# A change to a kernel

A Trainium2 kernel in Tile. Each change is traced through the code before it is run; then its result is given, and at the end why.

## The inputs

From the reference program:

~~~python
kernel_name = 'mk_xattn_ffn_d2_seqx_r4_1a9d7b'
~~~

The reference program's inputs, by name, type and shape:

~~~text
x: float32 [4, 512, 512]
ctx_1024: float32 [4, 512, 256]
L0_xattn_in_proj_w: float32 [512, 256]
L0_xattn_conv_w: float32 [512, 4]
L0_xattn_conv_b: float32 [512]
L0_xattn_x_proj_w: float32 [48, 512]
L0_xattn_dt_proj_w: float32 [512, 16]
L0_xattn_dt_proj_b: float32 [512]
L0_xattn_A_log: float32 [512, 16]
L0_xattn_D: float32 [512]
L0_ffn_gate_weight: float32 [64, 512]
L0_ffn_gate_up_proj: float32 [64, 384, 512]
L0_ffn_down_proj: float32 [64, 512, 192]
L0_ffn_similarity: float32 [64, 64]
L1_xattn_Wq: float32 [512, 2048]
L1_xattn_Wk: float32 [256, 2048]
L1_xattn_Wv: float32 [256, 2048]
L1_xattn_Wo: float32 [2048, 512]
L1_xattn_gq: float32 [128]
L1_xattn_gk: float32 [128]
L1_ffn_w1: float32 [2048, 512]
L1_ffn_w2: float32 [512, 2048]
~~~

## The kernel

This version passes the check below. Parts that the changes do not touch are left out, as marked.

~~~python
from contextlib import ExitStack
import concourse.bass as bass
import concourse.tile as tile
from concourse import mybir
from concourse._compat import with_exitstack
from concourse.masks import make_identity
F32 = mybir.dt.float32
F16 = mybir.dt.float16
BF16 = mybir.dt.bfloat16
I16 = mybir.dt.int16
I32 = mybir.dt.int32
U32 = mybir.dt.uint32
AF = mybir.ActivationFunctionType
ALU = mybir.AluOpType
AX = mybir.AxisListType
PSUM = bass.MemoryType.PSUM
DRAM = bass.MemoryType.DRAM
P = 128
B, S, DM = 4, 512, 512
NT = B * S // P
NC = DM // P
CTX = 256
EPS = 1e-5
DS, DC, DR = 16, 4, 16
NG = 4
# ... lines 26 to 37 stand in the diff
DH = 2048
RESET = 1e30
MAGIC = 12582912.0
class Common:
    def __init__(self, tc, pool):
        nc = tc.nc
        self.tc, self.nc, self.pool = tc, nc, pool
        self.ident = pool.tile([P, P], F32, name="ident")
        make_identity(nc, self.ident)
        self.ones = pool.tile([P, P], F32, name="ones")
        nc.vector.memset(self.ones, 1.0)
        self.half = pool.tile([P, 1], F32, name="mhalf")
        nc.vector.memset(self.half, -0.5)
    def gains(self, w):
        nc, pool = self.nc, self.pool
        g = pool.tile([HD, 2], F32, name="gains")
        nc.scalar.dma_start(g[:, 0:1], w["gq"])
        nc.scalar.dma_start(g[:, 1:2], w["gk"])
        self.gkq = pool.tile([HD, 1], F32, name="gkq")
        nc.gpsimd.tensor_tensor(self.gkq, g[:, 0:1], g[:, 1:2], ALU.mult)
        nc.gpsimd.tensor_scalar(self.gkq, self.gkq, HD ** -0.5, None, ALU.mult)
def rsqrt(nc, pool, out, v, tag):
    shape = list(out.shape)
    r = pool.tile(shape, F32, name=f"rs_r_{tag}", tag=f"rs_r_{tag}")
    t = pool.tile(shape, F32, name=f"rs_t_{tag}", tag=f"rs_t_{tag}")
    nc.scalar.activation(t, v, AF.Sqrt)
    nc.vector.reciprocal(r, t)
    nc.vector.tensor_tensor(t, r, r, ALU.mult)
    nc.vector.tensor_tensor(t, t, v, ALU.mult)
    nc.vector.tensor_scalar(t, t, -0.5, 1.5, ALU.mult, ALU.add)
    nc.vector.tensor_tensor(out, r, t, ALU.mult)
def layernorm_stats(nc, pool, xs, tag):
    n = len(xs)
    mv = pool.tile([P, n, 2], F32, name=f"mv_{tag}", tag=f"mv_{tag}")
    for i, x in enumerate(xs):
        st = pool.tile([P, 6], F32, name=f"st_{tag}", tag=f"st_{tag}")
        nc.vector.bn_stats(st, x)
        nc.vector.bn_aggr(mv[:, i, :], st)
    ve = pool.tile([P, n], F32, name=f"ve_{tag}", tag=f"ve_{tag}")
    nc.vector.tensor_scalar(ve, mv[:, :, 1], EPS, None, ALU.add)
    rstd = pool.tile([P, n], F32, name=f"rstd_{tag}", tag=f"rstd_{tag}")
    rsqrt(nc, pool, rstd, ve, tag)
    return mv, rstd
class Plan:
    def __init__(self):
        self.steps, self.count, self.now = [], 0, 0
    def at(self, time, f, *a):
        self.steps.append((time, self.count, f, a))
        self.count += 1
    def run(self):
        while self.steps:
            step = min(self.steps, key=lambda x: x[:2])
            self.steps.remove(step)
            self.now, _, f, a = step
            f(*a)
class Gate:
    W = E + SEL
    def __init__(self, cm, x_all, w, dr, const, work, row, psum):
        self.cm, self.x_all, self.dr = cm, x_all, dr
        self.work, self.row, self.psum = work, row, psum
        nc = self.nc = cm.nc
        self.gwT = const.tile([P, NC, E], F32, name="gwT")
        nc.sync.dma_start(self.gwT, w["gate_wT"].rearrange("(c p) e -> p c e", p=P))
        self.four = const.tile([P, TOPK], F32, name="four")
        nc.vector.memset(self.four, 2.0)
        self.s = {}
    def stats(self, t):
        nc = self.nc
        sts = self.work.tile([P, 6], F32, name="g_st")
        nc.vector.bn_stats(sts, self.x_all[:, t, :])
        mv = self.work.tile([P, 2], F32, name="g_mv")
        nc.vector.bn_aggr(mv, sts)
        ve = self.work.tile([P, 1], F32, name="g_ve")
        nc.gpsimd.tensor_scalar(ve, mv[:, 1:2], EPS, None, ALU.add)
        rstd = self.work.tile([P, 1], F32, name="g_rstd")
        nc.gpsimd.tensor_tensor(rstd, ve, self.cm.half, ALU.pow)
        self.s[t] = mv, rstd
    def norm(self, t):
        nc = self.nc
        mv, rstd = self.s[t]
# ... lines 118 to 125 left out
    def logits(self, t):
        nc = self.nc
        xT = self.row("xT").rearrange("p (c t) -> p c t", c=NC)
        nc.scalar.copy(xT, self.s[t])
# ... lines 130 to 132 left out
    def exps(self, t):
# ... lines 134 to 137 left out
        z = self.s[t] = self.work.tile([P, 3, self.W], F32, name="g_z")
        nc.gpsimd.memset(z[:, 0, E:], 2.0)
        nc.scalar.activation(z[:, 0, 0:E], pl, AF.Exp, bias=nmx)
    def top(self, t):
        nc = self.nc
        z = self.s.pop(t)
        top = self.work.tile([P, TOPK], F32, name="g_top")
# ... lines 145 to 153 left out
def ssm_phase(ctx, cm, x_all, w, kv, dr):
    tc, nc = cm.tc, cm.nc
    pool = {n: ctx.enter_context(tc.tile_pool(name=f"a_p{n}", bufs=n)) for n in (1, 2, 3, 4, 5, 6)}
    cp = ctx.enter_context(tc.tile_pool(name="a_const", bufs=1))
# ... lines 158 to 160 left out
    py = ctx.enter_context(tc.tile_pool(name="a_py", bufs=1, space=PSUM))
# ... lines 162 to 168 left out
    winT = pool[4].tile([P, KC, DM], F32, name="winT", tag="bb")
# ... lines 170 to 178 left out
    for at, rows_ in ((slice(0, DR), slice(0, DR)), (slice(R // 2, R), slice(DR, DR + 2 * DS))):
        nc.scalar.dma_start(xpT[:, :, at],
                            w["x_proj_wT"][:, rows_].rearrange("(c p) k -> p c k", p=P))
    dtT = cp.tile([DR + 1, DM], F32, name="dtT")
# ... lines 183 to 186 left out
    half = cp.tile([P, NC], F32, name="half")
    nc.vector.memset(half, -0.5)
    cm.gains(w)
    bc_dram = dp.tile([B, R // 2, S], F32, name="bc_dram")
    wcv_dram = dp.tile([P, KC, DC, DM], F32, name="wcv_dram")
# ... lines 192 to 202 left out
    def load_wcv(b, c):
        t = pool[2].tile([P, KC, DC, P], F32, name="wcvc")
        nc.sync.dma_start(t, wcv_dram[:, :, :, c * P:(c + 1) * P])
        st[b]["w"].append(t)
    def conv(b, c, parts):
        s = st[b]
        if 0 in parts:
            s["pin"] = ps.tile([P, S], F32, name="pin")
        for i in parts:
# ... lines 212 to 214 left out
    def take_conv(b, c):
        u = pool[6].tile([P, S], F32, name="u")
        nc.scalar.activation(u, st[b]["pin"], AF.Identity, bias=vecs["conv_b"][:, c:c + 1])
        st[b]["u"].append(u)
    def conv_0(c):
# ... lines 220 to 226 left out
        nc.scalar.copy(xin[:, DC - 1:], pin)
# ... lines 228 to 234 left out
        s["u"].append(u)
    def fold():
        cw = pool[4].tile([P, DC, DM], F32, name="cw", tag="cb")
        nc.sync.dma_start(cw, w["conv_wT"].unsqueeze(0).to_broadcast([P, DC, DM]))
        for k, tag in enumerate(("bb", "cb")):
            t = pool[4].tile([P, DC, DM], F32, name=f"wcv{k}", tag=tag)
            nc.gpsimd.tensor_tensor(t, winT[:, k:k + 1, :].to_broadcast([P, DC, DM]), cw,
# ... lines 242 to 250 left out
    def norm(b):
# ... lines 252 to 255 left out
        nc.gpsimd.tensor_tensor(s["rstd"], ve, half, ALU.pow)
# ... lines 257 to 259 left out
    def silu_gz(b):
        s = st[b]
        for c in range(NC):
# ... lines 263 to 265 left out
            s["gz"].append(gz)
# ... lines 267 to 274 left out
    def rows(b, g):
        for name, row in (("bb", g * NG), ("cb", DS + g * NG)):
# ... lines 277 to 279 left out
            st[b][name].append(t)
# ... lines 281 to 295 left out
    def steps_b(b, c):
# ... lines 297 to 305 left out
        s["delta"].append(delta)
        s["du"].append(du)
    VT = H // HG * (S // P)
    pvs, wvs = {}, {}
    def load_wv(n):
        g = n // (S // P) % (H // HG)
        cols = slice(g * HG * HD, (g + 1) * HG * HD)
        wvs[n // (S // P)] = t = pool[2].tile([P, KC, HG * HD], F32, name="Wv")
        nc.sync.dma_start(t, w["Wv"][:, cols].rearrange("(k p) e -> p k e", p=P))
    def values(b, n, Wv):
        g, kc = divmod(n, S // P)
        pv = pvs[b, n] = ps.tile([P, HG * HD], F32, name="pv")
        at = slice(DC - 1 + kc * P, DC - 1 + (kc + 1) * P)
# ... lines 319 to 321 left out
    def take_values(b, n):
        g, kc = divmod(n, S // P)
        v = pool[1].tile([P, HG * HD], F32, name="v")
        nc.scalar.copy(v, pvs.pop((b, n)))
        nc.sync.dma_start(kv["v"][b, g, :, kc, :], v)
    seq = [(b, c, i) for b in range(B) for c in range(NC) for i in range(NP)]
# ... lines 328 to 354 left out
    def turn_onto(yT, t, first, last):
        for lc in range(NC):
            nc.tensor.matmul(yT[:, lc, :], t[:, lc * P:(lc + 1) * P], cm.ident,
                             is_transpose=True, start=first and lc == 0, stop=last,
                             skip_group_check=True)
# ... lines 360 to 379 left out
    def take_gate(b, c):
        s = st[b]
        s["gzT"] = pool[1].tile([P, NC, P], F32, name="gzT")
        nc.scalar.copy(s["gzT"], s["pgz"])
# ... lines 384 to 388 left out
    def ahead(b, s):
# ... lines 390 to 412 left out
        if s == 20 and b + 1 < B:
            start(b + 1)
        if s == 20 and b + 1 == B:
            load_ctx(0, again=True)
        if s in (26, 28, 30, 31):
            rows(b, (26, 28, 30, 31).index(s))
# ... lines 419 to 424 left out
    def key_steps(b, s, ends):
        if 1 <= b < B - 1:
            for j, at in enumerate((3, 6, 11, 14)):
# ... lines 428 to 437 left out
        if b == B - 2 and ends and s in (18, 22):
            h = s - 18
            keys.load(h, h + HG, pool[2], "wcvc")
        if b == B - 1:
# ... lines 442 to 465 left out
    for g in range(DS // NG):
        rows(0, g)
    for b in range(1, B):
# ... lines 469 to 481 left out
    for q, (b, c, i) in enumerate(seq):
# ... lines 483 to 501 left out
        if b + 1 < B:
# ... lines 503 to 507 left out
        if q % 2:
            values((b + 1) % B, q % SL // 2, wvs[q // 8])
        elif q > 0:
            take_values(*last)
        last = (b + 1) % B, q % SL // 2
# ... lines 513 to 519 left out
    result(B - 1, NC - 1)
# ... lines 521 to 523 left out
def moe_phase(ctx, cm, x_all, w, kv, dr, out):
    tc, nc = cm.tc, cm.nc
    keep = ctx.enter_context(tc.tile_pool(name="b_keep", bufs=1))
    dp = ctx.enter_context(tc.tile_pool(name="b_dram", bufs=1, space=DRAM))
    y_dram = dp.tile([ROWS[E], DM], F32, name="y_dram")
    z_dram = dp.tile([NOV * P, DM], F32, name="z_dram")
    r = dict(wk=keep.tile([P, NT, TOPK], F32, name="wk"),
             pos=keep.tile([P, NT, TOPK], I32, name="pos"),
# ... lines 532 to 534 left out
             room=keep.tile([E, 1], F32, name="room"),
             many=keep.tile([1, 1], I32, name="many"))
    tern = Ternary(cm, keep, w)
    with ExitStack() as es:
        more = es.enter_context(tc.tile_pool(name="b_more", bufs=1))
# ... lines 540 to 545 left out
        many = nc.values_load(r["many"][0:1, 0:1], min_val=0, max_val=NOV)
        with tc.If(many > 0):
            rest(cm, x_all, w, dr["xn"], z_dram, r, many)
    with tc.manual_schedule():
        attend(cm, x_all, w, kv, y_dram, r["wk"], r["pos"], tern, out)
@with_exitstack
def combine(ctx, cm, x_all, y_dram, wk, pos):
    gp = ctx.enter_context(cm.tc.tile_pool(name="b_comb", bufs=8))
    for t in range(NT):
        for k in range(TOPK):
            combine_slot(cm, gp, x_all, y_dram, wk, pos, t, k)
def combine_slot(cm, pool, x_all, y_dram, wk, pos, t, k):
    nc = cm.nc
    yg = gather(nc, pool, "yg", DM, y_dram[:, :], pos[:, t, k:k + 1])
# ... lines 560 to 562 left out
def route(ctx, cm, x_all, w, kv, dr, r, more, keys, ex):
    tc, nc = cm.tc, cm.nc
    cp = ctx.enter_context(tc.tile_pool(name="r_const", bufs=1))
# ... lines 566 to 568 left out
    vec, gp, act, pe = nc.vector, nc.gpsimd, nc.scalar, nc.tensor
    plan = Plan()
    LOW, SL = 11, TOPK
# ... lines 572 to 575 left out
    def iota(shape, name, pattern, mult=0, dtype=I32):
# ... lines 577 to 579 left out
    def cast(t, name, dtype=F32):
        f = c[name] = cp.tile(list(t.shape), dtype, name=name)
        act.copy(f, t)
# ... lines 583 to 591 left out
    def made(name, shape, pattern, mult=0, dtype=F32):
# ... lines 593 to 599 left out
    def lanes():
        c["lanes"] = cp.tile([E, P], F16, name="lanes")
        act.copy(c["lanes"], c["lane"][0:E, :].to_broadcast([E, P]))
# ... lines 603 to 614 left out
    router = Gate(cm, x_all, w, dr, cp, p2, lambda n: p2.tile([P, DM], F32, name=f"g_{n}"),
# ... lines 616 to 618 left out
    def mask(t):
        z = router.top(t)
        vec.tensor_scalar(m48[:, t], z[:, 1:, 0:E], 0.0, None, ALU.is_lt)
# ... lines 622 to 630 left out
    def take_mask(h):
        act.copy(mT[:, h * HALF:(h + 1) * HALF, :], c["mT", h])
    def mapping():
# ... lines 634 to 657 left out
        vec.tensor_scalar(mapc, prim_c, 0.5, None, ALU.is_lt)
# ... lines 659 to 673 left out
    def ranks(h):
# ... lines 675 to 677 left out
        pe.matmul(pr.rearrange(f), c["onesb"], c["bias"].rearrange(f), start=True, stop=False,
                  skip_group_check=True)
        pe.matmul(pr.rearrange(f), c["before"], ch.rearrange(f), start=False, stop=False,
                  skip_group_check=True)
        for t in range((h + 1) * HALF - 1):
            n = min(HALF, (h + 1) * HALF - 1 - t)
            pe.matmul(pr[:, HALF - n:, :], c["ones"], bmid(chosen[:, t, :], n), start=False,
                      stop=t == (h + 1) * HALF - 2, skip_group_check=True)
    codes = r["codes"] = more.tile([P, NT, E], F32, name="codes")
    top = r["top"] = more.tile([P, NT, TOPK], F32, name="slot_codes")
    def code(h):
        at = slice(h * HALF, (h + 1) * HALF)
# ... lines 690 to 693 left out
    col = cp.tile([P, NT, TOPK], I16, name="slot_col")
    lin = cp.tile([P, NT, TOPK], I16, name="slot_lin")
    def decode(h):
        at = slice(h * HALF, (h + 1) * HALF)
        v = p2.tile([P, HALF, TOPK], I32, name="v")
        vec.tensor_scalar(v, top[:, at, :], -1.0, None, ALU.add)
        for out, op, by in ((col, ALU.arith_shift_right, 7), (lin, ALU.bitwise_and, P - 1)):
            t = p2.tile([P, HALF, TOPK], I32, name="v2")
# ... lines 702 to 723 left out
    def places():
# ... lines 725 to 729 left out
        vec.tensor_scalar(key, cnt, float(E), c["lane"][0:E, :], ALU.mult, ALU.subtract)
        ks = cp.tile([E, E], F32, name="keys")
        vec.scalar_tensor_tensor(ks, c["tot"], float(E), c["e"][0:E, :], ALU.mult, ALU.subtract)
        vec.tensor_scalar(ks, ks, key, None, ALU.is_gt)
        place = r["place"] = more.tile([E, 1], F32, name="place")
        vec.tensor_reduce(place, ks, AX.X, ALU.add)
        c["at"] = cp.tile([E, E], F16, name="at")
        vec.tensor_scalar(c["at"], c["e"][0:E, :], place, None, ALU.is_equal)
    def weight_rows():
        pp = small_psum([P, E])
        pe.matmul(pp, c["lanes"], c["at"], start=True, stop=True)
        rows = cp.tile([P, E], F32, name="rows")
        vec.tensor_scalar(rows, pp, float(P), c["lane"], ALU.mult, ALU.add)
        vec.tensor_copy(r["widx"], rows)
    def to_places():
        ls = cp.tile([P, 3, E], F16, name="ls")
        act.copy(ls, c["list"].rearrange("p (a e) -> p a e", a=3))
# ... lines 747 to 750 left out
        act.copy(lT, pl)
# ... lines 752 to 756 left out
    for t in range(NT):
        for name, d in zip(Gate.STEPS, (0, 2, 2.7, 3.8, 5.5, 7.2)):
# ... lines 759 to 774 left out
    plan.at(U + 5, places)
# ... lines 776 to 783 left out
class Keys:
    KC = CTX // P
    KB = S // P
    def __init__(self, cm, w, kv, small, row, psum, ctx, direct=None):
        self.cm, self.nc, self.w, self.kv = cm, cm.nc, w, kv
        self.small, self.row, self.psum, self.ctx, self.direct = small, row, psum, ctx, direct
        self.wk = {}
        self.pk = self.sq = self.pss = None
    def load(self, h0, h1, pool, tag):
        t = pool.tile([P, self.KC, (h1 - h0) * HD], F32, name="k_w", tag=tag)
        for h in range(h0, h1, HG):
            cols = slice(h * HD, min(h + HG, h1) * HD)
# ... lines 796 to 800 left out
        ctx, at = self.ctx(b)
# ... lines 802 to 812 left out
        self.nc.scalar.activation(sq, pk, AF.Square)
        self.nc.scalar.activation(kT, pk, AF.Copy, scale=self.cm.gkq)
        self.nc.sync.dma_start(self.kv["k"][b, h], kT)
        self.pk, self.sq = None, (b * H + h, sq)
    def squares(self):
        if self.sq is None:
            return
        i, sq = self.sq
        pss = self.psum([P, self.KB], "kpss")
        for j in range(self.KB):
            self.nc.tensor.matmul(pss[:, j:j + 1], sq[:, j * P:(j + 1) * P], self.cm.ones[:, 0:1],
                                  start=True, stop=True)
        self.sq, self.pss = None, (i, pss)
    def take(self):
        if self.pss is None:
            return
        i, pss = self.pss
        if self.direct is None:
            ms = self.small.tile([P, self.KB], F32, name="k_ms")
        else:
            ms, self.direct = self.direct[:, 0:self.KB], self.direct[:, self.KB:]
        self.nc.scalar.activation(ms, pss, AF.Copy, bias=EPS, scale=1.0 / HD)
        if self.direct is None:
            self.nc.sync.dma_start(self.kv["ms"][:, i * self.KB:(i + 1) * self.KB], ms)
        self.pss = None
def gather(nc, pool, name, width, table, index):
    n = index.shape[0]
    t = pool.tile([P, width], F32, name=name)
    nc.gpsimd.indirect_dma_start(out=t[0:n, :], out_offset=None, in_=table,
                                 in_offset=bass.IndirectOffsetOnAxis(ap=index, axis=0))
    return t
class Expert:
    def __init__(self, cm, wp, sp, yp, ps, pg, po, w, xn_dram):
        self.cm, self.nc = cm, cm.nc
        self.wp, self.sp, self.yp, self.ps, self.pg, self.po = wp, sp, yp, ps, pg, po
        self.w, self.xn_dram = w, xn_dram
    def load(self, widx, toks):
        s = {}
        self.load_rows(s, toks)
        self.load_weights(s, widx)
        return s
    def load_rows(self, s, toks):
        s["n"] = [t.shape[0] for t in toks]
        s["xg"] = [gather(self.nc, self.wp, f"xg{min(j, 1)}", DM, self.xn_dram[:, :], t)
                   for j, t in enumerate(toks)]
    def load_weights(self, s, widx):
        nc = self.nc
        s["wg"] = gather(nc, self.wp, "wg", NC * 2 * FI, self.w["gate_up"], widx).rearrange(
            "p (c f) -> p c f", c=NC)
        s["wd"] = gather(nc, self.wp, "wd", 2 * DM, self.w["down"], widx).rearrange(
            "p (j h) -> p j h", j=2)
    def turn_x(self, s, j):
        nc = self.nc
        if j >= len(s["n"]):
            return
        if j == 0:
            s["xT"] = self.sp.tile([P, NC, 3 * P], F32, name="xT")
        n = s["n"][j]
        pt = self.ps.tile([P, NC, P], F32, name="pt")
        for c in range(NC):
            nc.tensor.transpose(pt[:, c, 0:n], s["xg"][j][0:n, c * P:(c + 1) * P],
                                self.cm.ident[0:n, 0:n])
        out = s["xT"][:, :, j * P:j * P + n]
        (nc.vector.tensor_copy if j == 1 else nc.scalar.copy)(out, pt[:, :, 0:n])
    def gate_up(self, s, m):
        nc, n = self.nc, sum(s["n"])
        if m == 0:
            s["pg"] = []
            s["sg"] = self.sp.tile([P, 2, 3 * P], F32, name="sg")
            s["h"] = self.sp.tile([P, 2, 3 * P], F32, name="h")
        pgs, sg, h = s["pg"], s["sg"], s["h"]
        pg = self.pg.tile([P, 3 * P], F32, name="pg")
        for c in range(NC):
            nc.tensor.matmul(pg[:, 0:n], s["wg"][:, c, m * P:(m + 1) * P], s["xT"][:, c, 0:n],
                             start=c == 0, stop=c == NC - 1)
        pgs.append(pg)
        if m == 0:
            nc.scalar.activation(sg[:, 0, 0:n], pg[:, 0:n], AF.Silu)
        elif m == 1:
            nc.scalar.activation(sg[FL:, 1, 0:n], pg[0:FL, 0:n], AF.Silu)
# ... lines 893 to 916 stand in the diff
        self.st = [{} for _ in range(E)]
        self.ex = Expert(cm, wp, None, None, None, None, None, w, dr["xn"])
    def load_weights(self, i):
        if i < E:
            self.ex.load_weights(self.st[i], self.r["widx"][:, i:i + 1])
    def load_rows(self, i):
        if i < E:
            self.ex.load_rows(self.st[i], [
                self.r["tok"][0:min(P, ROOM[i] - j * P), j, i:i + 1]
                for j in range(BASE[i + 1] - BASE[i])])
    def run(self, tern, more, keys, kv):
        with ExitStack() as es:
            self.run_in(es, tern, more, keys, kv)
    def run_in(self, ctx, tern, more, keys, kv):
        cm, ex, st = self.cm, self.ex, self.st
        tc = cm.tc
        ex.sp = ctx.enter_context(tc.tile_pool(name="e_s", bufs=2))
        ex.yp = ctx.enter_context(tc.tile_pool(name="e_y", bufs=3))
        ex.ps = ctx.enter_context(tc.tile_pool(name="e_ps", bufs=2, space=PSUM))
        ex.pg = ctx.enter_context(tc.tile_pool(name="e_pg", bufs=3, space=PSUM))
        ex.po = ctx.enter_context(tc.tile_pool(name="e_po", bufs=3, space=PSUM))
        tp = ctx.enter_context(tc.tile_pool(name="e_t", bufs=2))
        kp = ctx.enter_context(tc.tile_pool(name="e_k", bufs=1))
        key_list = key_tasks(keys, self.w, kp, ex.ps)
        slots, norms = slot_tasks(cm, self.dr, kv, self.r, more, ex.ps)
        tasks = slots + tern.tasks(tp, ex.ps) + norms
        many = len(tasks)
        done = 0
        self.load_rows(0)
        self.load_rows(1)
        for i in range(E + 2):
            self.load_rows(i + 2)
            self.load_weights(i + 2)
            keys.take()
            for m in range(3):
                if 1 <= i <= E:
                    ex.gate_up(st[i - 1], m)
                if i < E:
                    ex.turn_x(st[i], m)
            if i >= 2 and key_list:
                key_list.pop(0)()
            if i >= 2:
                ends = list(range(ROWS[i - 2], ROWS[i - 1], P)) + [ROWS[i - 1]]
                ex.down(st[i - 2], [self.y_dram[r0:r1, :] for r0, r1 in zip(ends, ends[1:])])
                while tasks and done < (i - 1) * many / E:
                    tasks.pop(0)()
                    done += 1
            keys.squares()
        assert not tasks and not key_list
def key_tasks(keys, w, pool, ps):
    nc = keys.nc
    left = [(1, h) for h in range(H)] + [(b, h) for b in (2, 3) for h in range(HG, 2 * HG)]
    ctx = {}
    keys.row = lambda n: pool.tile([P, S], F32, name=f"k_{n}")
    keys.psum = lambda shape, name: ps.tile(shape, F32, name=name, tag="pt")
    keys.ctx = lambda b: (ctx[b], 0)
    def load(b0, h0, b, h):
        if b != b0:
            t = ctx[b] = pool.tile([P, CTX // P, S], F32, name="k_ctx")
            nc.sync.dma_start(t, w["ctxT"][:, b * S:(b + 1) * S].rearrange("(k p) s -> p k s",
                                                                           p=P))
        if h // HG != h0 // HG:
            keys.load(h // HG * HG, (h // HG + 1) * HG, pool, "k_w")
    def task(n):
        keys.task(*left[n])
        keys.evict()
        if n + 1 < len(left):
            load(*left[n], *left[n + 1])
    load(-1, -1, *left[0])
    return [lambda n=n: task(n) for n in range(len(left))]
def slot_tasks(cm, dr, kv, r, pool, ps):
    nc = cm.nc
    vec, gp, act, pe = nc.vector, nc.gpsimd, nc.scalar, nc.tensor
    c = {}
    codes, chosen = r["codes"], r["chosen"]
    wt = r["weights"] = pool.tile([P, NT, E], F32, name="wt")
# ... lines 993 to 1018 stand in the diff
        vec.tensor_copy(e, i)
        c["limit"] = pool.tile([E, 1], F32, name="s_limit")
        vec.tensor_tensor(c["limit"], room, e, ALU.add)
        vec.tensor_tensor(first, first, e, ALU.subtract)
    def many():
        pp = ps.tile([1, 1], F32, name="pmany", tag="pt")
        pe.matmul(pp, r["nov"], cm.ones[0:E, 0:1], start=True, stop=True)
        vec.tensor_copy(r["many"], pp)
    def row(name):
        d = pool.tile([E, E], F32, name="s_diag")
        vec.tensor_scalar(d, cm.ident[0:E, 0:E], c[name], None, ALU.mult)
        pp = ps.tile([P, E], F32, name="prow", tag="pt")
        pe.matmul(pp, cm.ones[0:E, :], d, start=True, stop=True)
        c[name] = pool.tile([P, E], F32, name=f"s_{name}_row")
        vec.tensor_copy(c[name], pp)
    def load():
        nc.sync.dma_start(wt, dr["z"][:, :, 0, 0:E].rearrange("t p e -> p t e"))
    def weigh(n):
        if n == 0:
            vec.tensor_tensor(wt, wt, r["m48"][:, :, 0, :], ALU.mult)
        elif n == 1:
            s = pool.tile([P, NT], F32, name="s_sum")
            vec.tensor_reduce(s, wt, AX.X, ALU.add)
            vec.tensor_scalar(s, s, 1e-12, None, ALU.max)
            vec.reciprocal(s, s)
            vec.tensor_tensor(wt, wt, s.unsqueeze(2).to_broadcast([P, NT, E]), ALU.mult)
    def remap(q):
        at = slice(q * NC, (q + 1) * NC)
        pt = ps.tile([E, NC, P], F32, name="pwT", tag="pt")
        for j in range(NC):
            pe.transpose(pt[:, j, :], wt[:, q * NC + j, :], cm.ident)
        wT = pool.tile([E, NC, P], F32, name="s_wT")
        act.copy(wT, pt)
        pw = ps.tile([P, NC, E], F32, name="pw", tag="pt")
        for j in range(NC):
            pe.matmul(pw[:, j, :], wT[:, j, :], r["map"], start=True, stop=True)
        act.copy(wt[:, at, :], pw)
    def inside(n):
        if n == 0:
            vec.tensor_tensor(tmp, codes, bmid(c["limit"], NT), ALU.is_le)
        elif n == 1:
            vec.tensor_tensor(tmp, tmp, chosen, ALU.mult)
        elif n == 2:
            vec.tensor_tensor(codes, codes, bmid(c["first"], NT), ALU.add)
        elif n == 3:
            vec.tensor_tensor(codes, codes, tmp, ALU.mult)
    def tops(q):
        for t in range(q * NC, (q + 1) * NC):
            vec.max(top[:, t, :], codes[:, t, :])
    def weight(k, n):
        if n == 0:
            vec.tensor_tensor(tmp, codes, top[:, :, k:k + 1].to_broadcast([P, NT, E]),
                              ALU.is_equal)
        elif n == 1:
            vec.tensor_tensor(tmp, tmp, wt, ALU.mult)
        else:
            vec.tensor_reduce(r["wk"][:, :, k:k + 1], tmp, AX.X, ALU.add)
    def finish():
        f = pool.tile([P, NT, TOPK], F32, name="s_f")
        vec.tensor_scalar(f, top, 0.5, None, ALU.is_ge)
        vec.tensor_tensor(r["wk"], r["wk"], f, ALU.mult)
        vec.tensor_scalar(f, top, -1.0, 0.0, ALU.add, ALU.max)
        vec.tensor_copy(r["pos"], f)
    KB = S // P
    late = {b * H + h for b, h in KEYS_LATE}
    cols = []
    for k in range(B * H + 1):
        if k < B * H and k not in late:
            if not cols or cols[-1][1] < k * KB:
                cols.append([k * KB, k * KB])
            cols[-1][1] += KB
    n = sum(c1 - c0 for c0, c1 in cols)
    def key_norms(step):
        if step == 0:
            c["rk"] = pool.tile([P, n], F32, name="krk")
            at = 0
            for c0, c1 in cols:
                nc.sync.dma_start(c["rk"][:, at:at + c1 - c0], kv["ms"][:, c0:c1])
                at += c1 - c0
        elif step == 1:
            rsqrt(nc, pool, c["rk"], c["rk"], "k")
        else:
# ... lines 1101 to 1103 left out
            rows = pool.tile([P, P], F32, name="krows")
            act.copy(rows[0:a1 - a0, :], pt[0:a1 - a0, :])
            at = 0
            for c0, c1 in cols:
                lo, hi = max(at, a0), min(at + c1 - c0, a1)
                if lo < hi:
                    nc.sync.dma_start(kv["r"][c0 + lo - at:c0 + hi - at, :],
                                      rows[lo - a0:hi - a0, :])
                at += c1 - c0
    calls = [(load,), (rooms,), (many,), (row, "limit"), (row, "first"), (weigh, 0), (weigh, 1)]
    calls += [(inside, n) for n in range(4)] + [(tops, q) for q in range(NT // NC)]
    calls += [(remap, q) for q in range(NT // NC)]
    calls += [(weight, k, i) for k in range(TOPK) for i in range(3)] + [(finish,)]
# ... lines 1117 to 1119 left out
def rest(ctx, cm, x_all, w, xn_dram, z_dram, r, many):
    tc, nc = cm.tc, cm.nc
    vec, gp = nc.vector, nc.gpsimd
    cp = ctx.enter_context(tc.tile_pool(name="o_const", bufs=1))
    p2 = ctx.enter_context(tc.tile_pool(name="o_p2", bufs=2))
    shape = [P, NT, TOPK]
    def iota(shape, name, pattern, mult=0, dtype=F32):
# ... lines 1127 to 1132 left out
    iota_b = iota([P, NOV], "b", [[1, NOV]])
    iota_b16 = iota([P, NOV], "b16", [[1, NOV]], dtype=F16)
# ... lines 1135 to 1137 left out
    tok = cp.tile([P, NOV], I32, name="o_tok")
    widx = cp.tile([P, NOV], I32, name="o_widx")
    with tc.tile_pool(name="o_ps", bufs=1, space=PSUM) as ps:
        ends = []
        for name, op in (("before", ALU.is_gt), ("upto", ALU.is_ge)):
# ... lines 1143 to 1149 left out
            ends.append(e)
        shift = cp.tile([E, 1], F32, name="o_shift")
        vec.tensor_scalar(shift, ends[0], float(P), r["room"], ALU.mult, ALU.subtract)
# ... lines 1153 to 1158 left out
        vec.tensor_scalar(diag, cm.ident[0:E, 0:E], r["room"], None, ALU.mult)
# ... lines 1160 to 1168 left out
        ef, inner, over, wo, row = (cp.tile(shape, F32, name=f"o_{n}")
                                    for n in ("ef", "inner", "over", "wo", "row"))
        vec.tensor_copy(ef, ei)
        vec.tensor_copy(inner, ri)
        for k in range(TOPK):
# ... lines 1174 to 1186 left out
        vec.tensor_scalar(row, row, float(1 << 15), None, ALU.add)
        vec.tensor_tensor(row, row, over, ALU.mult)
        vec.tensor_scalar(row, row, float(1 << 15), None, ALU.subtract)
        rowz = cp.tile(shape, F32, name="o_rowz")
        vec.tensor_scalar(rowz, row, 0.0, None, ALU.max)
        pos = cp.tile(shape, I32, name="o_pos")
        vec.tensor_copy(pos, rowz)
        rowi = cp.tile(shape, I32, name="o_rowi")
        vec.tensor_copy(rowi, row)
        parts = []
        for name, op, by in (("blk", ALU.arith_shift_right, 7), ("lin", ALU.bitwise_and, P - 1)):
# ... lines 1198 to 1201 left out
            parts.append(f)
        ptok = ps.tile([P, NOV], F32, name="o_ptok")
        for t in range(NT):
            for k in range(TOPK):
                ob = p2.tile([P, NOV], F16, name="o_ob")
                vec.tensor_scalar(ob, iota_b16, parts[0][:, t, k:k + 1], None, ALU.is_equal)
                ol = p2.tile([P, P], F16, name="o_ol")
                vec.tensor_scalar(ol, iota_p16, parts[1][:, t, k:k + 1], tokf[:, t:t + 1],
                                  ALU.is_equal, ALU.mult)
                nc.tensor.matmul(ptok, ol, ob, start=t == 0 and k == 0,
                                 stop=t == NT - 1 and k == TOPK - 1)
        vec.tensor_copy(tok, ptok)
        done = cp.tile([E, NOV], F32, name="o_done")
        vec.tensor_scalar(done, iota_b[0:E, :], ends[1], None, ALU.is_ge)
        pe = ps.tile([P, NOV], F32, name="o_pe")
        nc.tensor.matmul(pe, cm.ones[0:E, :], done, start=True, stop=True)
        rows = cp.tile([P, NOV], F32, name="o_rows")
        vec.tensor_scalar(rows, pe, float(E - 1), None, ALU.min)
        vec.tensor_scalar(rows, rows, float(P), lane, ALU.mult, ALU.add)
        vec.tensor_copy(widx, rows)
    zero = cp.tile([P, DM], F32, name="o_zero")
    vec.memset(zero, 0.0)
    for j in range(NOV):
# ... lines 1225 to 1230 left out
        at = wp.tile([P, 2], I32, name="o_at")
# ... lines 1232 to 1238 left out
    combine(cm, x_all, z_dram, wo, pos)
class Ternary:
# ... lines 1241 to 1247 left out
    def tasks(self, pool, ps):
# ... lines 1249 to 1258 left out
        loads = [(n, c) for n in range(2) for _ in range(2) for c in range(NC)]
        ready = []
        def fetch():
            if loads:
                ready.append(load(*loads.pop(0)))
# ... lines 1264 to 1267 left out
        def mean(n):
# ... lines 1269 to 1272 left out
            nc.vector.tensor_scalar(self.mean[n], pm, 1.0 / (DM * DH), EPS, ALU.mult, ALU.max)
# ... lines 1274 to 1290 left out
def attend(ctx, cm, x_all, w, kv, y_dram, wk, pos, tern, out):
# ... lines 1292 to 1294 left out
    pmm = ctx.enter_context(tc.tile_pool(name="c_pmm", bufs=3, space=PSUM))
    psc = ctx.enter_context(tc.tile_pool(name="c_psc", bufs=2, space=PSUM))
    ptr = ctx.enter_context(tc.tile_pool(name="c_ptr", bufs=2, space=PSUM))
    pav = ctx.enter_context(tc.tile_pool(name="c_pav", bufs=1, space=PSUM))
    W4 = HG * HD
    KB = S // P
    NG4 = H // HG
    half = pool[1].tile([P, HG], F32, name="half")
    nc.vector.memset(half, -0.5)
    groups = [(b, g) for b in range(B) for g in range(NG4)]
# ... lines 1305 to 1307 left out
    rows = [(t, k) for t in range(NT) for k in range(TOPK)]
    ygs = []
    def fetch(n):
        for _ in range(n):
            t, k = rows.pop(0)
            ygs.append((gather(nc, pool[4], "yg", DM, y_dram[:, :], pos[:, t, k:k + 1]), t, k))
    def add(n):
        for _ in range(n):
# ... lines 1316 to 1318 left out
    def stats(t, name):
# ... lines 1320 to 1326 left out
        nc.gpsimd.tensor_tensor(rstd, ve, half[:, 0:1], ALU.pow)
        st[name, t] = mv, rstd
    def normed(t, name):
        mv, rstd = st.pop((name, t))
        xn = st[name, t] = pool[1].tile([P, DM], F32, name=f"xn_{name}")
        nc.vector.tensor_scalar(xn, x_all[:, t, :], mv[:, 0:1], rstd, ALU.subtract, ALU.mult)
        return xn
    def turn_x(t):
# ... lines 1335 to 1339 left out
        nc.scalar.copy(xnTs[t], pt)
# ... lines 1341 to 1347 left out
    def load_o(b, g):
        s = st[b, g]
        s["Wo"] = pool[2].tile([P, HG, DM], F32, name="Wo")
        nc.sync.dma_start(s["Wo"], w["Wo"][g * W4:(g + 1) * W4, :].rearrange("(h p) e -> p h e",
                                                                             p=P))
    def load_kv(n):
        if n < len(heads):
# ... lines 1355 to 1358 left out
            first = (b * H + g * HG + h) * KB
            r = kv["r"][first:first + KB, :].rearrange("n p -> (n p)")
# ... lines 1361 to 1378 left out
    def norm_q(b, g):
# ... lines 1380 to 1384 left out
        nc.gpsimd.tensor_tensor(rq, ms, half, ALU.pow)
# ... lines 1386 to 1390 left out
    def turn_q(b, g, i):
# ... lines 1392 to 1398 left out
        nc.scalar.copy(s["qT"][:, :, i * P:(i + 1) * P], pt)
# ... lines 1400 to 1414 left out
    def turn(n, i):
        if i == 0:
            eTs[n] = pool[1].tile([P, KB, S], F32, name="eT")
        e, _ = es.pop((n, i))
# ... lines 1419 to 1421 left out
        nc.scalar.copy(eTs[n][:, :, i * P:(i + 1) * P], pt)
    def values(n):
        po = pav.tile([HD, S], F32, name="po")
        eT, v = eTs.pop(n), vs.pop(n)
        for kc in range(KB):
            nc.tensor.matmul(po, v[:, kc, :], eT[:, kc, :], start=kc == 0, stop=kc == KB - 1)
        oTs[n] = pool[7].tile([HD, S], F32, name="oT")
        nc.scalar.copy(oTs[n], po)
    def project(j, i, pool=pmm, tag="pmm"):
        b, g = groups[j]
        px = pool.tile([P, DM], F32, name="px", tag=tag)
# ... lines 1433 to 1452 left out
    def turn_b(qT, q, n, name):
# ... lines 1454 to 1456 left out
        nc.scalar.copy(qT, pt)
# ... lines 1458 to 1462 left out
    def ffn_xq(t):
        sc, de = ff.pop(t)
        xq = pool[1].tile([P, DM], BF16, name="xq")
# ... lines 1466 to 1494 left out
    def ffn_hq(t, n):
        hid, hq, sc, de = ff[t]
        at = slice(n * CH, (n + 1) * CH)
# ... lines 1498 to 1503 left out
    def ffn_down(t):
        *_, de = ff.pop(t)
        hT = ff.pop("hT")
        po = pmm.tile([P, DM], F32, name="pf", tag="pmm")
        for c in range(NH):
            nc.tensor.matmul(po, hT[:, c, :], w2[:, c, :], start=c == 0, stop=c == NH - 1)
        ff[t] = de, po
    def ffn_y(t):
        de, po = ff.pop(t)
        y = ff[t] = pool[1].tile([P, DM], F32, name="y", tag="sq" if t >= NT - NC else "xn_d")
        nc.vector.scalar_tensor_tensor(y, po, de, x_all[:, t, :], ALU.mult, ALU.add)
# ... lines 1515 to 1517 left out
    def put(where, u, f, *a):
        where.setdefault(u, []).append((f, *a))
    last = len(groups) - 1
    for n, (b, g, h) in enumerate(heads):
# ... lines 1522 to 1537 left out
        at = n % H
        if b + 1 < B:
            for k in range(3):
                if 0 <= 3 * (at - 2) + k < NC * TOPK:
                    put(back, u + k, add, 1)
            if 0 <= 3 * (at - 1) < NC * TOPK:
                put(back, u + 2, fetch, min(3, NC * TOPK - 3 * (at - 1)))
# ... lines 1545 to 1574 left out
    keys = Keys(cm, w, kv, small, lambda n: pool[7].tile([P, S], F32, name=f"k_{n}", tag="oT"),
                lambda shape, name: (pav if name == "kpss" else psc).tile(
                    shape, F32, name=name, tag="po" if name == "kpss" else "psc"),
                lambda b: (ctx_k[b], 0), direct=ms)
    first, end = KEYS_LATE[0][1], KEYS_LATE[-1][1] + 1
    load_ctx(2, "hq")
    keys.load(first, end, pool[1], "hid")
# ... lines 1582 to 1588 left out
    def later(time, f, *a):
        steps.append((time, len(steps), f, a))
    GAP, FLIGHT = 1.25, 3.5
    for n in range(NC * TOPK):
        later(n * GAP, fetch, 1)
        later(n * GAP + FLIGHT, add, 1)
    for i in range(NC):
        end = (i + 1) * TOPK * GAP + FLIGHT
        later(end, stats, i, "c")
        later(end + 2.5, normed, i, "c")
        later(end + 3, turn_x, i)
        for g, t in ((0, end + 4), (1, end + 9)):
# ... lines 1601 to 1604 left out
        later(end + 14, scores, 0, i)
        if i < KB - 1:
            later(end + 18, weights, 0, i)
        if i < KB - 2:
            later(end + 19, turn, 0, i)
# ... lines 1610 to 1616 left out
    def last_keys():
# ... lines 1618 to 1620 left out
        pr = pav.tile([n_ms, P], F32, name="pkr", tag="po")
        nc.tensor.transpose(pr, ms, cm.ident)
        rows = pool[7].tile([n_ms, P], F32, name="k_rows", tag="oT")
        nc.scalar.copy(rows, pr)
        for b in (2, 3):
            at = (b * H + first) * KB
            nc.sync.dma_start(kv["r"][at:at + n_ms // 2, :],
                              rows[(b - 2) * n_ms // 2:(b - 1) * n_ms // 2, :])
    for i, (b, h) in enumerate(KEYS_LATE):
        later(5 + 2.7 * i, some_keys, b, h)
    later(5 + 2.7 * len(KEYS_LATE), last_keys)
    for *_, f, a in sorted(steps, key=lambda x: x[:2]):
# ... lines 1633 to 1654 left out
    t0 = (B - 1) * NC
    def first(i):
# ... lines 1657 to 1660 left out
    for i in range(2):
        first(i)
# ... lines 1663 to 1665 left out
    for i in range(NC + 1):
# ... lines 1667 to 1689 left out
        if i + 2 < NC:
            first(i + 2)
@with_exitstack
def whole(ctx, tc, io):
    nc = tc.nc
    keep = ctx.enter_context(tc.tile_pool(name="keep", bufs=1))
    x_all = keep.tile([P, NT, DM], F32, name="x_all")
    cm = Common(tc, keep)
    dp = ctx.enter_context(tc.tile_pool(name="kv", bufs=1, space=DRAM))
    kv = dict(v=dp.tile([B, H // HG, P, S // P, HG * HD], F32, name="v_dram"),
              k=dp.tile([B, H, HD, S], F32, name="k_dram"),
              ms=dp.tile([P, B * H * (S // P)], F32, name="ms_dram"),
              r=dp.tile([B * H * (S // P), P], F32, name="r_dram"))
    dr = dict(xn=dp.tile([B * S, DM], F32, name="xn_dram"),
              z=dp.tile([NT, P, 3, Gate.W], F32, name="z_dram"))
# ... lines 1705 to 1707 left out
def kernel(**inputs):
# ... lines 1709 to 1718 left out
    arrays = {
        "x": get("x").reshape(B * S, DM),
        "ctxT": get("ctx_1024").reshape(B * S, CTX).T,
# ... lines 1722 to 1727 left out
        "dt_proj_b": get(a + "dt_proj_b").reshape(1, DM),
# ... lines 1729 to 1734 left out
        .reshape(E * P, 2 * DM),
# ... lines 1736 to 1749 left out
    io["out"] = nc.dram_tensor("out", (B * S, DM), F32, kind="ExternalOutput").ap()
# ... lines 1751 to 1753 left out
    return r.results[0]["out"].reshape(B, S, DM)
~~~

## The check

Each version is built for the chip and then run in the instruction-level simulator with its race detector on. The run must end, and the outputs must be finite and agree with the reference within bounds. A version can fail by a data race, a semaphore race, a deadlock, NaN or inf, wrong values, a read of memory that it has not written, or a refusal by the build. The simulator fills memory that was never written with NaN and refuses most reads of bytes that still belong to an earlier tile. Tile gives a tile its slot at its first write; tiles of one tag take their slots in the order in which the code first writes them, while other ready work may be reordered; a deadlock over slots is found when the kernel is built.

## Change 1, to the kernel above

~~~diff
--- before.py
+++ after.py
@@ -26,12 +26,15 @@
 E, TOPK, SEL, FI = 64, 8, 4, 192
 THRESH = 0.5
 FL = FI - P
-FIRST, THREE = ((96, 4), (64, 16), (32, 42)), 42
-ROOM = [2 * P + next((m for m, end in FIRST if i < end), 0) for i in range(E)]
+ROOMS = ((352, 2), (328, 4), (312, 8), (300, 12), (292, 16), (284, 24), (276, 30), (268, 36),
+         (264, 40), (256, 46), (248, 54), (240, 58), (232, E))
+THREE = 40
+LESS = [(m - less, end) for (m, end), less in zip(ROOMS, [m for m, _ in ROOMS[1:]] + [0])]
+ROOM = [next(m for m, end in ROOMS if i < end) for i in range(E)]
 BASE = [2 * i + min(i, THREE) for i in range(E + 1)]
 ROWS = [sum(ROOM[:i]) for i in range(E + 1)]
 NB = BASE[E]
-NOV = (B * S * TOPK - (P + 1)) // P
+NOV = (B * S * TOPK - (ROOM[-1] - P + 1)) // P
 H, HD = 16, 128
 HG = 4
 KEYS_LATE = [(b, h) for b in (2, 3) for h in range(8, H)]
@@ -893,24 +896,38 @@
             nc.vector.tensor_tensor(h[FL:, 1, 0:n], sg[FL:, 1, 0:n], pg[FL:, 0:n], ALU.mult)
         else:
             nc.vector.tensor_tensor(h[:, 0, 0:n], sg[:, 0, 0:n], pg[:, 0:n], ALU.mult)
-            n = s["n"][0]
             nc.scalar.copy(h[0:FL, 1, 0:n], h[FL:, 1, 0:n])
     def down(self, s, outs):
-        nc = self.nc
-        pos = []
-        for j, n in enumerate(s["n"]):
-            po = self.po.tile([P, DM], F32, name="po")
-            nc.tensor.matmul(po[0:n, :], s["h"][:, 0, j * P:j * P + n], s["wd"][:, 0, :],
-                             start=True, stop=False)
-            pos.append(po)
-        for j, n in enumerate(s["n"]):
-            half = slice(0, FL) if j == 0 else slice(FL, P)
-            nc.tensor.matmul(pos[j][0:n, :], s["h"][half, 1, j * P:j * P + n],
-                             s["wd"][half, 1, :], start=False, stop=True)
-        for j, (n, po, out) in enumerate(zip(s["n"], pos, outs)):
+        nc, n, h, wd, W = self.nc, s["n"], s["h"], s["wd"], DM // 2
+        rows = [slice(j * P, j * P + m) for j, m in enumerate(n)]
+        halves = slice(0, FL), slice(FL, P)
+        narrow = len(n) == 3 and n[2] <= P // 2
+        wide = n[:2] if narrow else n
+        pos = [self.po.tile([P, DM], F32, name="po") for _ in n]
+        for j, m in enumerate(wide):
+            nc.tensor.matmul(pos[j][0:m, :], h[:, 0, rows[j]], wd[:, 0, :], start=True, stop=False)
+        if narrow:
+            parts = [(pos[2][i * FL:i * FL + n[2], 0:W], slice(i * W, (i + 1) * W))
+                     for i in range(2)]
+            for out, at in parts:
+                nc.tensor.matmul(out, h[:, 0, rows[2]], wd[:, 0, at], start=True, stop=False)
+            for (out, at), half in zip(parts, halves):
+                nc.tensor.matmul(out, h[half, 1, rows[2]], wd[half, 1, at], start=False, stop=True)
+        for j, m in enumerate(wide):
+            half = halves[j % 2]
+            nc.tensor.matmul(pos[j][0:m, :], h[half, 1, rows[j]], wd[half, 1, :], start=False,
+                             stop=True)
+        for j, (m, out) in enumerate(zip(n, outs)):
             yo = self.yp.tile([P, DM], F32, name="yo")
-            (nc.scalar.copy if j == 1 else nc.vector.tensor_copy)(yo[0:n, :], po[0:n, :])
-            nc.sync.dma_start(out, yo[0:n, :])
+            if narrow and j == 2:
+                for (po, at), half, copy in zip(parts, halves,
+                                                (nc.scalar.copy, nc.vector.tensor_copy)):
+                    y = yo[half.start:half.start + m, 0:W]
+                    copy(y, po)
+                    nc.sync.dma_start(out[:, at], y)
+            else:
+                (nc.scalar.copy if j == 1 else nc.vector.tensor_copy)(yo[0:m, :], pos[j][0:m, :])
+                nc.sync.dma_start(out, yo[0:m, :])
 class Experts:
     def __init__(self, cm, w, dr, y_dram, r, wp):
         self.cm, self.w, self.dr, self.y_dram, self.r, self.wp = cm, w, dr, y_dram, r, wp
@@ -993,26 +1010,24 @@
     tmp = pool.tile([P, NT, E], F32, name="slot_tmp")
     LOW = 11
     top = pool.tile([P, NT, TOPK], F32, name="slot_top")
-    def room_of(out, places, t):
-        vec.tensor_scalar(out, places, float(FIRST[0][1]), None, ALU.is_lt)
-        vec.tensor_scalar(out, out, float(FIRST[0][0] - FIRST[1][0]), float(2 * P), ALU.mult,
-                          ALU.add)
-        for (m, end), less in zip(FIRST[1:], [m for m, _ in FIRST[2:]] + [0]):
-            vec.tensor_scalar(t, places, float(end), float(m - less), ALU.is_lt, ALU.mult)
-            vec.tensor_tensor(out, out, t, ALU.add)
     def rooms():
         place, room, nov = r["place"], r["room"], r["nov"]
         t = pool.tile([E, 1], F32, name="s_t")
-        room_of(room, place, t)
+        for n, (less, end) in enumerate(LESS):
+            out = room if n == 0 else t
+            vec.tensor_scalar(out, place, float(end), float(less), ALU.is_lt, ALU.mult)
+            if n > 0:
+                vec.tensor_tensor(room, room, t, ALU.add)
         vec.tensor_tensor(nov, r["count"], room, ALU.subtract)
         vec.tensor_scalar(nov, nov, 0.0, None, ALU.max)
         vec.tensor_scalar(nov, nov, 63.5, 1.0 / P, ALU.add, ALU.mult)
         vec.tensor_scalar(nov, nov, MAGIC, MAGIC, ALU.add, ALU.subtract)
         first = c["first"] = pool.tile([E, 1], F32, name="s_first")
-        vec.tensor_scalar(first, place, float(2 * P), None, ALU.mult)
-        for (m, end), less in zip(FIRST, [m for m, _ in FIRST[1:]] + [0]):
-            vec.tensor_scalar(t, place, float(end), float(m - less), ALU.min, ALU.mult)
-            vec.tensor_tensor(first, first, t, ALU.add)
+        for n, (less, end) in enumerate(LESS):
+            out = first if n == 0 else t
+            vec.tensor_scalar(out, place, float(end), float(less), ALU.min, ALU.mult)
+            if n > 0:
+                vec.tensor_tensor(first, first, t, ALU.add)
         i = pool.tile([E, 1], I32, name="s_i")
         gp.iota(i, pattern=[[0, 1]], base=0, channel_multiplier=1 << LOW)
         e = c["lane"] = pool.tile([E, 1], F32, name="s_e")
~~~

### Trace

1. The diff, hunk by hunk.
- Constants: `ROOMS` replaces `FIRST`; `THREE` goes 42 → 40; `LESS` is new; `ROOM`, `ROWS`, `BASE`, `NB` and `NOV` change. `y_dram`, `z_dram`, `r["tok"]` and the `[P, NOV]` tiles in `rest` are touched.
- `gate_up`: `n = s["n"][0]` is removed, so the ScalarE copy `h[0:FL, 1] ← h[FL:, 1]` covers all `sum(s["n"])` columns.
- `down`: a new `narrow` path for the third row block splits the output over partitions 0.. and 64.. of `pos[2]` (tag `po`, pool `e_po`, 3 banks). It has new `halves`, two copies and two DMAs from one `yo`.
- `rooms`: `room` and `first` are summed from `LESS`.

2. Constants. `FL` = 192 − 128 = 64 and `W` = 256. Places 0..39 have `ROOM` from 352 down to 264, all above 256, so three blocks. Places 40..63 have 256 down to 232, so two blocks. This agrees with `THREE = 40`, and `NB` = 128 + 40 = 168.
- Third block `n[2]` = `ROOM` − 256: 96 (places 0, 1), 72 (places 2, 3), then 56, 44, 36, 28, 20, 12, 8.
- `narrow` needs `n[2] <= 64`, so it holds for places 4..39.
- Second blocks of two-block experts are 128, 120, 112 or 104 rows.
- `ends` for place 4 gives pieces of 128, 128 and 56. For place 63 it gives 128 and 104. Both match `s["n"]`.

3. `rooms`. `LESS` = (24,2), (16,4), (12,8), …, (8,58), (232,64). Summing `less` where `place < end` telescopes: place 0 gives 352, place 4 gives 352 − 24 − 16 = 312, place 63 gives 232. `first` = Σ min(place, end)·less = Σ over i < place of `ROOM[i]` = `ROWS[place]`; place 3 gives 48 + 48 + 3·312 = 1032 = 352 + 352 + 328. All the changed operations are on VectorE through tracked tiles, and `room` and `first` are written at n = 0 before they are read. `NOV` = (16384 − 105) // 128 = 127, equal to the old (16384 − 129) // 128 = 126 plus one. That is 508 bytes of fp32, inside a bank. The lines that fill `r["tok"]` are left out.

4. The widened copy. `h[FL:, 1, 0:n]` is written at m = 1 over the full `n` = `sum(s["n"])`, so the copy at m = 2 reads written bytes only. Both halves of `h[:, 1]` then hold every column. The new readers `h[0:64, 1, rows[2]]` (j = 2 in the wide path, i = 0 in the narrow path) are covered by that write. Is `wd[0:64, 1]` valid? The old code read `wd[0:64, 1]` for j = 0 and `wd[64:, 1]` otherwise against the same `h` values, so both halves carry the same 64 weight rows.

5. Wide path, place 0 (n = 128, 128, 96). Three `start=True` matmuls go into `pos[0..2]`, three live tiles in three banks. The closing matmuls use half 0, half 1, half 0. `pos[0]` and `pos[1]` take different row tiles but lie in different banks. `pos[2]` takes row tile 0 again, in its own bank. Each group clears only its own bank, so the sums are right.

6. Narrow path, accumulation bits, place 4 (n[2] = 56). `parts[0]` = `pos[2][0:56, 0:256]` and `parts[1]` = `pos[2][64:120, 0:256]`. The two `start=True` matmuls clear quadrants 0–1 and quadrants 2–3 of the one bank. The Trainium skill, "PSUM — Partial Sum Buffer", states that the zero region is the bank times the quadrants written and that groups in different quadrants are independent. The second start therefore leaves the first group's bits set. The weight columns `at` = 0:256 and 256:512 match the DMA targets `out[:, at]`. Both of these matmuls use all 128 rows, so they differ only in column tile. The values close correctly.

7. Narrow path, closing matmuls:
`nc.tensor.matmul(out, h[half, 1, rows[2]], wd[half, 1, at], start=False, stop=True)`.
- i = 0: operands start at partition 0 with K = 64, so row tile 0; output at partitions 0..55 of the bank of `pos[2]`.
- i = 1: operands start at partition 64, so row tile 64; output at partitions 64..119 of the same bank.

The two are adjacent on TensorE, and nothing waits between them: they write different partitions, so no data dependency exists, and Tile gives two TensorE instructions queue order only. Matmuls in distinct row groups run concurrently, starting a few ns apart. Is one bank allowed for both? The Trainium skill, "PSUM — Partial Sum Buffer", quotes the tiling guide: different column tiles may use one bank on disjoint partitions at once, but different row tiles cannot access the same bank at the same time, and software must synchronise them. The quoted rule is per bank and makes no exception for quadrants. The measured collision was in one bank and quadrant, while these two writes lie in quadrants 0–1 and 2–3, so the measurement alone does not cover this pair. The stated rule does. Tile's guard excludes exactly this case and asks for one PSUM tile per row tile. The old code met that: half 0 went to `pos[0]` and half 1 to `pos[1]` and `pos[2]`. The new code puts both row tiles into `pos[2]`. This is an unordered pair of PSUM bank accesses, first at place 4 and again for every place up to 39.

8. Evacuation. ScalarE reads `pos[2][0:56]` and VectorE reads `pos[2][64:120]`. These are different quadrants, and Tile also serialises two engines on one bank within a tensor. Each copy keeps its start partition (0 → 0, 64 → 64) and reads only columns 0:256, which were written. The two DMAs read the parts of `yo` just written and fill disjoint column halves of the same `y_dram` rows, so all 512 columns are written.

9. Slots. There are at most three `po` tiles per expert in 3 bufs, as before. In the narrow path `pos[2]` is first written after `pos[0]` and `pos[1]`, in code order. Their release depends only on the previous expert's copies, which need `yo` slots freed by DMAs; no cycle forms. Tile shapes in SBUF are unchanged apart from one more column in the `NOV` tiles.

10. Weighing. The constants, `rooms`, the widened copy, the written-bits and the slot order all close. The open item is step 7: two row tiles write one PSUM bank back to back with no wait, in 36 of the 64 experts. It appears on every schedule, since the pair is adjacent in program order. The doubt is whether the conflict is judged per bank or per bank and quadrant; under the second reading the version passes, and a refusal at build is a smaller possibility. On the per-bank rule as stated, the forecast is a PSUM bank conflict at the first narrow expert.

Verdict before the run: it fails with a data race (chance of passing: 42 in 100).

### Result

The version passed the check. It also gave the right result on a Trainium2 chip.

## Why change 1 passed

A near version failed with a data race:

~~~text
PsumBankConflict: PSUM bank conflict (core 0): PE WRITE(po_5348) and the earlier PE WRITE(po_5348) both use PSUM bank 6, partitions 0-31, and nothing orders them: the earlier instruction is PE instruction #2206 and engine PE is only synchronized with PE instructions through #2190. PSUM collision: two Tensor Engine matmuls from different row tiles (stationary operands at SBUF partitions 0 and 64, tiling mode 64x128) write the same PSUM bank quadrant (partitions 0-95 and 0-95) without ordering. The PE array runs different row tiles of one tiling mode concurrently; on trn2 this is NRT error 1004 (PSUM_COLLISION) at 4 or more fp32 columns per matmul and silently wrong sums at 1-2 columns.
[cut]
~~~

From that version to this one:

~~~diff
--- before.py
+++ after.py
@@ -899,23 +899,34 @@
             nc.scalar.copy(h[0:FL, 1, 0:n], h[FL:, 1, 0:n])
     def down(self, s, outs):
-        nc = self.nc
-        pos = []
-        for j, n in enumerate(s["n"]):
-            po = self.po.tile([P, DM], F32, name="po")
-            nc.tensor.matmul(po[0:n, :], s["h"][:, 0, j * P:j * P + n], s["wd"][:, 0, :],
-                             start=True, stop=False)
-            pos.append(po)
-        low, high, left, right = slice(0, FL), slice(FL, P), slice(0, DM // 2), slice(DM // 2, DM)
-        parts = [(0, low, slice(0, DM)), (1, high, slice(0, DM)), (2, low, left), (2, high, right)]
-        for j, half, at in parts:
-            if j < len(pos):
-                n = s["n"][j]
-                nc.tensor.matmul(pos[j][0:n, at], s["h"][half, 1, j * P:j * P + n],
-                                 s["wd"][half, 1, at], start=False, stop=True,
-                                 skip_group_check=j == 2)
-        for j, (n, po, out) in enumerate(zip(s["n"], pos, outs)):
+        nc, n, h, wd, W = self.nc, s["n"], s["h"], s["wd"], DM // 2
+        rows = [slice(j * P, j * P + m) for j, m in enumerate(n)]
+        halves = slice(0, FL), slice(FL, P)
+        narrow = len(n) == 3 and n[2] <= P // 2
+        wide = n[:2] if narrow else n
+        pos = [self.po.tile([P, DM], F32, name="po") for _ in n]
+        for j, m in enumerate(wide):
+            nc.tensor.matmul(pos[j][0:m, :], h[:, 0, rows[j]], wd[:, 0, :], start=True, stop=False)
+        if narrow:
+            parts = [(pos[2][i * FL:i * FL + n[2], 0:W], slice(i * W, (i + 1) * W))
+                     for i in range(2)]
+            for out, at in parts:
+                nc.tensor.matmul(out, h[:, 0, rows[2]], wd[:, 0, at], start=True, stop=False)
+            for (out, at), half in zip(parts, halves):
+                nc.tensor.matmul(out, h[half, 1, rows[2]], wd[half, 1, at], start=False, stop=True)
+        for j, m in enumerate(wide):
+            half = halves[j % 2]
+            nc.tensor.matmul(pos[j][0:m, :], h[half, 1, rows[j]], wd[half, 1, :], start=False,
+                             stop=True)
+        for j, (m, out) in enumerate(zip(n, outs)):
             yo = self.yp.tile([P, DM], F32, name="yo")
-            (nc.scalar.copy if j == 1 else nc.vector.tensor_copy)(yo[0:n, :], po[0:n, :])
-            nc.sync.dma_start(out, yo[0:n, :])
+            if narrow and j == 2:
+                for (po, at), half, copy in zip(parts, halves,
+                                                (nc.scalar.copy, nc.vector.tensor_copy)):
+                    y = yo[half.start:half.start + m, 0:W]
+                    copy(y, po)
+                    nc.sync.dma_start(out[:, at], y)
+            else:
+                (nc.scalar.copy if j == 1 else nc.vector.tensor_copy)(yo[0:m, :], pos[j][0:m, :])
+                nc.sync.dma_start(out, yo[0:m, :])
 class Experts:
     def __init__(self, cm, w, dr, y_dram, r, wp):
~~~

The riskiest place is the pair of closing matmuls of the narrow path, `nc.tensor.matmul(out, h[half, 1, rows[2]], wd[half, 1, at], start=False, stop=True)`: row tiles 0 and 64 write one bank with no wait between them. The line that keeps it right is `pos[2][i * FL:i * FL + n[2], 0:W]` under `n[2] <= P // 2`: the outputs stay in partitions 0–63 and 64–127, so they share no quadrant. Places 0 to 3 (third blocks of 96 and 72 rows) take the wide path, one closing matmul per bank.

The deciding rule comes from the message: the collision is two row tiles writing "the same PSUM bank quadrant". The Trainium skill, "PSUM — Partial Sum Buffer", measured it per bank × quadrant, but also quotes the tiling guide's ban on row tiles sharing a bank, which is wider than the message. This version shares the bank and gave the right result on a chip.

The near version ran `(2, low, left), (2, high, right)` into `pos[j][0:n, at]`: different columns, same partitions. The message names `po`, stationary operands at partitions 0 and 64, and output partitions 0-95 twice, which fits the 96-row third block of places 0 and 1. Both writes carry the one name `po_5348`, and that pair is the only one in `down` that sends both halves into one tile.

The trace in hindsight. Step 7 isolated the right pair and noted that the writes "lie in quadrants 0–1 and 2–3", then decided "The stated rule does" and called it "an unordered pair of PSUM bank accesses". The pair is indeed unordered; the false step was to judge the conflict per whole bank, on the wider wording, after noting that the measurement did not cover this pair. The page it cited gives bank × quadrant in its terms, in its measured row-tile collision and in its closing guard rule; the whole bank appears in the quoted guide, in Tile's caution and as the simple version of that guard rule. In the code, `i * FL` as output start and `n[2] <= P // 2` bound the two outputs to disjoint quadrants for every narrow place (at most 56 rows: 0..55 and 64..119). Step 10 named that reading and ranked it second.

Step 3's figures hold: 16279 // 128 = 127, old 16255 // 128 = 126; "equal to ... plus one" is an observation, not a check. The other counts (168 blocks, 36 narrow places) recount correctly.

To carry over. When a change puts matmuls from different row tiles of one tiling mode into one bank of a PSUM tile and nothing orders them, compute the output partitions of each at the largest row count the guard admits: a shared 32-partition quadrant of that bank is the collision even with disjoint columns, and disjoint quadrants passed here in the simulator and on a chip.
